# Last batch's cross-tile attention term moved from fp32 to split float32r matmuls, with hand-offs between the scalar, vector and Pool engines

A Trainium2 kernel in raw Bass, reviewed for correctness before it was run.

## The reference

~~~python
import numpy as np
import jax
import jax.numpy as jnp
def _softmax(x, axis=-1):
    return jax.nn.softmax(x, axis=axis)
def _gelu(x):
    return jax.nn.gelu(x, approximate=True)
def _silu(x):
    return jax.nn.silu(x)
def _sigmoid(x):
    return jax.nn.sigmoid(x)
def _layernorm(x, axis=-1, eps=1e-05):
    m = jnp.mean(x, axis=axis, keepdims=True)
    v = jnp.var(x, axis=axis, keepdims=True)
    return (x - m) / jnp.sqrt(v + eps)
def _scatter_add(tgt, idx, src, axis=0):
    return tgt.at[idx].add(src)
def _segment_sum(src, seg, n):
    return jax.ops.segment_sum(src, seg, n)
kernel_name = 'mk_cond_resid_d4_seqx_r4_4c448d'
def setup_inputs(seed: int=0):
    np.random.seed(seed)
    _w = jnp.asarray
    def _rec_inputs():
        import jax
        import jax.numpy as jnp
        _rk = jax.random.key(seed)
        x = -7.109e-05 + 0.9999 * jax.random.normal(jax.random.fold_in(_rk, 1), (4, 512, 256), jnp.float32)
        _lenS = 512 - jax.random.randint(jax.random.fold_in(_rk, 7), (4,), 0, max(1, 512 // 4) + 1, jnp.int32)
        _lenS2 = 512 - jax.random.randint(jax.random.fold_in(_rk, 8), (4,), 0, max(1, 512 // 4) + 1, jnp.int32)
        itok_B_0_8 = jax.random.randint(jax.random.fold_in(_rk, 11), (4,), 0, 9, jnp.int32)
        itok_B_0_7 = jax.random.randint(jax.random.fold_in(_rk, 12), (4,), 0, 8, jnp.int32)
        itok_B_0_2 = jax.random.randint(jax.random.fold_in(_rk, 13), (4,), 0, 3, jnp.int32)
        return (x, itok_B_0_8, itok_B_0_7, itok_B_0_2)
    x, itok_B_0_8, itok_B_0_7, itok_B_0_2 = _rec_inputs()
    def _L0_cond_setup():
        import jax, jax.numpy as jnp
        import numpy as np
        LN_EPS = 1e-05
        key = jax.random.key(seed)
        ks = jax.random.split(key, 8)
        B, S, H, A, L = (32, 512, 256, 64, 10)
        return {'hidden_states': jax.random.normal(ks[0], (B, S, H), dtype=jnp.float32), 'language_ids': jax.random.randint(ks[1], (B,), 0, L, dtype=jnp.int64), 'W1': jax.random.normal(ks[2], (L, H, A), dtype=jnp.float32) * (1.0 / np.sqrt(H)), 'b1': jnp.zeros((L, A), dtype=jnp.float32), 'W2': jax.random.normal(ks[3], (L, A, H), dtype=jnp.float32) * (1.0 / np.sqrt(A)), 'b2': jnp.zeros((L, H), dtype=jnp.float32), 'gamma': jnp.ones((L, H), dtype=jnp.float32), 'beta': jnp.zeros((L, H), dtype=jnp.float32)}
    _L0_cond_all = _L0_cond_setup()
    _L0_cond_in = {k: v for k, v in _L0_cond_all.items() if k in ('W1', 'b1', 'W2', 'b2', 'gamma', 'beta')}
    del _L0_cond_all
    def _L1_cond_setup():
        import jax, jax.numpy as jnp
        import numpy as np
        S, O, H = (8, 256, 256)
        B, N = (32, 128)
        key = jax.random.key(seed)
        k1, k2, k3, k4 = jax.random.split(key, 4)
        x = jax.random.normal(k1, (B, N, H), dtype=jnp.float32)
        subject_id = jax.random.randint(k2, (B,), 0, S)
        wbound = jnp.sqrt(2.0 / 6.0) * jnp.sqrt(3.0 / H)
        weight = jax.random.uniform(k3, (S, O, H), minval=-wbound, maxval=wbound, dtype=jnp.float32)
        bbound = 1.0 / jnp.sqrt(H)
        bias = jax.random.uniform(k4, (S, O), minval=-bbound, maxval=bbound, dtype=jnp.float32)
        return {'x': x, 'subject_id': subject_id, 'weight': weight, 'bias': bias}
    _L1_cond_all = _L1_cond_setup()
    _L1_cond_in = {k: v for k, v in _L1_cond_all.items() if k in ('weight', 'bias')}
    del _L1_cond_all
    def _L2_cond_setup():
        import jax, jax.numpy as jnp
        import numpy as np
        B, S, D, F, E = (8, 256, 256, 1024, 4)
        def _dense(x, wi, wo):
            return jax.nn.relu(x @ wi) @ wo
        key = jax.random.key(seed)
        ks = jax.random.split(key, 10)
        scale = 0.02
        return {'hidden_states': jax.random.normal(ks[0], (B, S, D), jnp.float32), 'type_idx': jax.random.randint(ks[1], (B,), 0, 3, jnp.int32), 'expert_wi': jax.random.normal(ks[2], (E, D, F), jnp.float32) * scale, 'expert_wo': jax.random.normal(ks[3], (E, F, D), jnp.float32) * scale, 'share_wi': jax.random.normal(ks[4], (3, D, F), jnp.float32) * scale, 'share_wo': jax.random.normal(ks[5], (3, F, D), jnp.float32) * scale, 'gate_vecs': jnp.array([[0.22, 0.22, 0.2, 0.2], [0.2, 0.22, 0.22, 0.2], [0.2, 0.2, 0.22, 0.22]], jnp.float32), 'gate_w1': jax.random.normal(ks[6], (4 * D, D), jnp.float32) * scale, 'gate_w2': jax.random.normal(ks[7], (D, 4), jnp.float32) * scale}
    _L2_cond_all = _L2_cond_setup()
    _L2_cond_in = {k: v for k, v in _L2_cond_all.items() if k in ('expert_wi', 'expert_wo', 'share_wi', 'share_wo', 'gate_vecs', 'gate_w1', 'gate_w2')}
    del _L2_cond_all
    def _L3_cond_setup():
        import jax, jax.numpy as jnp
        import numpy as np
        NEG_INF = -1e+30
        key = jax.random.key(seed)
        k1, k2, k3, k4, k5 = jax.random.split(key, 5)
        B, S, D, A = (16, 256, 256, 64)
        hidden = jax.random.normal(k1, (B, S, D), dtype=jnp.float32)
        W1 = jax.random.normal(k2, (D, A), dtype=jnp.float32) / np.sqrt(D)
        b1 = jax.random.normal(k3, (A,), dtype=jnp.float32) * 0.01
        v = jax.random.normal(k4, (A,), dtype=jnp.float32) / np.sqrt(A)
        prompt_type_ids = jax.random.randint(k5, (B,), 0, 3, dtype=jnp.int32)
        return {'hidden': hidden, 'W1': W1, 'b1': b1, 'v': v, 'prompt_type_ids': prompt_type_ids}
    _L3_cond_all = _L3_cond_setup()
    _L3_cond_in = {k: v for k, v in _L3_cond_all.items() if k in ('W1', 'b1', 'v')}
    del _L3_cond_all
    return {'x': x, 'itok_B_0_8': itok_B_0_8, 'itok_B_0_7': itok_B_0_7, 'itok_B_0_2': itok_B_0_2, 'L0_cond_W1': _L0_cond_in['W1'], 'L0_cond_b1': _L0_cond_in['b1'], 'L0_cond_W2': _L0_cond_in['W2'], 'L0_cond_b2': _L0_cond_in['b2'], 'L0_cond_gamma': _L0_cond_in['gamma'], 'L0_cond_beta': _L0_cond_in['beta'], 'L1_cond_weight': _L1_cond_in['weight'], 'L1_cond_bias': _L1_cond_in['bias'], 'L2_cond_expert_wi': _L2_cond_in['expert_wi'], 'L2_cond_expert_wo': _L2_cond_in['expert_wo'], 'L2_cond_share_wi': _L2_cond_in['share_wi'], 'L2_cond_share_wo': _L2_cond_in['share_wo'], 'L2_cond_gate_vecs': _L2_cond_in['gate_vecs'], 'L2_cond_gate_w1': _L2_cond_in['gate_w1'], 'L2_cond_gate_w2': _L2_cond_in['gate_w2'], 'L3_cond_W1': _L3_cond_in['W1'], 'L3_cond_b1': _L3_cond_in['b1'], 'L3_cond_v': _L3_cond_in['v']}
def reference(x, itok_B_0_8, itok_B_0_7, itok_B_0_2, L0_cond_W1, L0_cond_b1, L0_cond_W2, L0_cond_b2, L0_cond_gamma, L0_cond_beta, L1_cond_weight, L1_cond_bias, L2_cond_expert_wi, L2_cond_expert_wo, L2_cond_share_wi, L2_cond_share_wo, L2_cond_gate_vecs, L2_cond_gate_w1, L2_cond_gate_w2, L3_cond_W1, L3_cond_b1, L3_cond_v):
    import jax
    import jax.numpy as jnp
    def _L0_cond_ref(hidden_states, language_ids, W1, b1, W2, b2, gamma, beta):
        import jax, jax.numpy as jnp
        import numpy as np
        LN_EPS = 1e-05
        w1 = W1[language_ids]
        w2 = W2[language_ids]
        h = jnp.einsum('bsh,bha->bsa', hidden_states, w1) + b1[language_ids][:, None, :]
        h = jax.nn.relu(h)
        adapted = jnp.einsum('bsa,bah->bsh', h, w2) + b2[language_ids][:, None, :]
        x = hidden_states + adapted
        mean = jnp.mean(x, axis=-1, keepdims=True)
        var = jnp.mean(jnp.square(x - mean), axis=-1, keepdims=True)
        normed = (x - mean) * jax.lax.rsqrt(var + LN_EPS)
        return normed * gamma[language_ids][:, None, :] + beta[language_ids][:, None, :]
    def _L1_cond_ref(x, subject_id, weight, bias):
        import jax, jax.numpy as jnp
        import numpy as np
        S, O, H = (8, 256, 256)
        B, N = (32, 128)
        W = weight[subject_id]
        b = bias[subject_id]
        y = jnp.einsum('bnh,boh->bno', x, W) + b[:, None, :]
        return y
    def _L2_cond_ref(hidden_states, type_idx, expert_wi, expert_wo, share_wi, share_wo, gate_vecs, gate_w1, gate_w2):
        import jax, jax.numpy as jnp
        import numpy as np
        B, S, D, F, E = (8, 256, 256, 1024, 4)
        def _dense(x, wi, wo):
            return jax.nn.relu(x @ wi) @ wo
        s0 = _dense(hidden_states, share_wi[0], share_wo[0])
        s1 = _dense(hidden_states, share_wi[1], share_wo[1])
        s2 = _dense(hidden_states, share_wi[2], share_wo[2])
        idx_a = type_idx
        idx_b = type_idx + 1
        out_a = jnp.einsum('bsf,bfd->bsd', jax.nn.relu(jnp.einsum('bsd,bdf->bsf', hidden_states, expert_wi[idx_a])), expert_wo[idx_a])
        out_b = jnp.einsum('bsf,bfd->bsd', jax.nn.relu(jnp.einsum('bsd,bdf->bsf', hidden_states, expert_wi[idx_b])), expert_wo[idx_b])
        p = jax.nn.softmax(gate_vecs / 0.1, axis=-1)
        wa = p[type_idx, idx_a][:, None, None]
        wb = p[type_idx, idx_b][:, None, None]
        expert_out = out_a * wa + out_b * wb
        gi = jnp.concatenate([expert_out[:, 0], s0[:, 0], s1[:, 0], s2[:, 0]], axis=-1)
        g = jax.nn.softmax(jax.nn.relu(gi @ gate_w1) @ gate_w2, axis=-1)
        out = expert_out * g[:, 0, None, None] + s0 * g[:, 1, None, None] + s1 * g[:, 2, None, None] + s2 * g[:, 3, None, None]
        return out
    def _L3_cond_ref(hidden, W1, b1, v, prompt_type_ids):
        import jax, jax.numpy as jnp
        import numpy as np
        NEG_INF = -1e+30
        B, S, D = hidden.shape
        attn_in = jnp.tanh(jnp.einsum('bsd,da->bsa', hidden, W1) + b1)
        scores = jnp.einsum('bsa,a->bs', attn_in, v)
        idx = jnp.arange(S)
        j = idx[:, None]
        l = idx[None, :]
        prefix_m = l <= j
        postfix_m = l >= j
        cloze_m = l != j
        pt = prompt_type_ids[:, None, None]
        mask = jnp.where(pt == 0, prefix_m[None], jnp.where(pt == 1, postfix_m[None], cloze_m[None]))
        masked_scores = jnp.where(mask, scores[:, None, :], NEG_INF)
        p = jax.nn.softmax(masked_scores, axis=-1)
        cnt = jnp.sum(mask, axis=-1).astype(hidden.dtype)
        pooled = jnp.einsum('bjl,bld->bjd', p, hidden) / cnt[..., None]
        return pooled
    x = x + _L0_cond_ref(x, itok_B_0_8, L0_cond_W1, L0_cond_b1, L0_cond_W2, L0_cond_b2, L0_cond_gamma, L0_cond_beta)
    x = x + _L1_cond_ref(x, itok_B_0_7, L1_cond_weight, L1_cond_bias)
    x = x + _L2_cond_ref(x, itok_B_0_2, L2_cond_expert_wi, L2_cond_expert_wo, L2_cond_share_wi, L2_cond_share_wo, L2_cond_gate_vecs, L2_cond_gate_w1, L2_cond_gate_w2)
    x = x + _L3_cond_ref(x, L3_cond_W1, L3_cond_b1, L3_cond_v, itok_B_0_2)
    return x
_drawn_inputs = setup_inputs
def setup_inputs(seed=0):
    import zlib
    import numpy as np
    out = dict(_drawn_inputs(seed))
    spreads = {'L0_cond_b1': (0.0, 0.267),
     'L0_cond_b2': (0.0, 0.1),
     'L0_cond_gamma': (1.0, 0.2),
     'L0_cond_beta': (0.0, 0.1)}
    factors = {'L1_cond_bias': 3.563,
     'L2_cond_expert_wi': 4.949,
     'L2_cond_expert_wo': 4.105,
     'L2_cond_gate_vecs': 44.819,
     'L2_cond_gate_w1': 8.0,
     'L2_cond_gate_w2': 8.0,
     'L3_cond_W1': 13.357,
     'L3_cond_b1': 64.0,
     'L3_cond_v': 3.926}
    for name, (base, spread) in spreads.items():
        noise = np.random.default_rng([zlib.crc32(name.encode()), seed]).standard_normal(out[name].shape)
        drawn = base * np.exp(spread * noise) if base else spread * noise
        out[name] = jnp.asarray(drawn.astype(out[name].dtype))
    for name, factor in factors.items():
        out[name] = (out[name] * factor).astype(out[name].dtype)
    return out
~~~

## The kernel before

This version passed the check below.

Parts that the change does not touch are left out, as marked.

~~~python
from contextlib import ExitStack
import concourse.bass as bass
from concourse import mybir
ALU = mybir.AluOpType
ACT = mybir.ActivationFunctionType
AX = mybir.AxisListType
F32 = mybir.dt.float32
F32R = mybir.dt.float32r
BF16 = mybir.dt.bfloat16
I32 = mybir.dt.int32
P = 128
NEG = -1e30
LN_EPS = 1e-5
GATE_TEMP = 0.1
class Steps:
    def __init__(self, sem, names, first=0):
        self.sem, self.names, self.first = sem, names.split(), first
    def at(self, i, name):
        return i * len(self.names) + (self.names.index(name) + 1 - self.first * len(self.names))
def cond_resid_program(
    nc, x, lang_id, subj_id, type_id,
    L0_W1, L0_b1, L0_W2, L0_b2, L0_gamma, L0_beta,
# ... lines 23 to 25 left out
):
    B, S, D = x.shape
    KD = D // P
    R = S // P
    A = L0_W1.shape[2]
    F = L2_share_wi.shape[2]
    CH = F // P
    NETS = 2 + L2_share_wi.shape[0]
    NG = NETS - 1
    SLOTS = NETS * CH
    PAIRS = SLOTS // 2
    RING = 5
    AHEAD = 3
    HALVES = 2 * NETS
    HP = CH // 4
    NT = L2_gate_vecs.shape[0]
    NE = L2_gate_vecs.shape[1]
    assert 2 * A == P
    assert PAIRS % RING == 0 and HALVES % 2 == 0 and HP == 2
    A_SLOT = dict(xT=24, hid=26, subj_w=27, adapt=28, stats=29, xb=31, norm=30, normT=32, x1_hi=33, x1_lo=35, y=36, base=37)
    GATE_SUM = {23: 0, 27: 1, 38: 2}
    C_SLOT = dict(gate=1, logits=2, gates=3, comb=3, x3_split=7, rows=8, mask=9, val=10, att=10, scores=12, prefix=13, suffix=14,
                  max=15, edge=16, exp=17, split=18, tsum=19, out=21)
    HB = 3
    LAG = HB - 1
    NET_AT = (2, 0, 1, 3, 4)
    GROUP_AT = (0, 1, 1, 2, 3)
    GROUP_FIRST = (0, CH, 3 * CH, 4 * CH)
    GROUP_END = (CH, 3 * CH, 4 * CH, 5 * CH)
    GATE_OF = (1, 0, 2, 3)
    GROUP_BANKS = ((1, 0), (2, 0), (1, 0), (2, 0))
    LATE_TSUM = SLOTS - CH
    HS = S // 2
    HALF0_END = SLOTS - CH // 2 - 1
    END_BASE, END_GATE = SLOTS // 2 + 2, HALF0_END + 2
    WARM_XT, WARM_ADAPT, WARM_SUBJ, WARM_NORM, WARM_HALF = 7, 2, 2, 5, 5
    with ExitStack() as ctx:
        def sb(name, shape, dt=F32):
            return ctx.enter_context(nc.sbuf_tensor(name, shape, dt))
        def psum(name, shape):
            return ctx.enter_context(nc.psum_tensor(name, shape, F32))
        def sem(name):
            return ctx.enter_context(nc.semaphore(name))
# ... lines 69 to 71 left out
        G = 32
# ... lines 73 to 89 left out
        NPAR = 6 + R
# ... lines 91 to 103 left out
        ONE_HI, ONE_LO = A, A + G
# ... lines 105 to 158 left out
        VW = D + 2
        val_hi = sb("val_hi", [P, R, VW], F32R)
        val_lo = sb("val_lo", [P, R, VW], F32R)
        mask = sb("mask", [P, P], BF16)
        shut = sb("shut", [P, R])
        top_min = sb("top_min", [P, R])
        top_max = sb("top_max", [P, R])
        tile_top = sb("tile_top", [P, R])
        below_top = sb("below_top", [P, R])
        own_sel = sb("own_sel", [P, R])
        own_top = sb("own_top", [P, 1])
        w_bias = sb("w_bias", [P, R])
        edge = sb("edge", [P, R])
        EW = P + 1
        edge_st = sb("edge_st", [P, R * EW], F32R)
        edge_diag = sb("edge_diag", [P, R, G])
        tsum = sb("tsum", [P, VW], F32R)
        last_tsum = sb("last_tsum", [G, VW])
        values_end = sb("values_end", [P, R, VW])
        wgt = sb("wgt", [P, 2, S])
        wgt_st = sb("wgt_st", [P, S], F32R)
        prob = sb("prob", [P, 2, S])
        prob_hi = sb("prob_hi", [P, S], F32R)
        prob_lo = sb("prob_lo", [P, S], F32R)
        den = sb("den", [P, R])
        rden = sb("rden", [P, R])
        den_late = sb("den_late", [P, R])
        rden_late = sb("rden_late", [P, R])
        out_rows = sb("out_rows", [P, R, D])
        ps_hid = psum("ps_hid", [P, HB, S])
# ... lines 189 to 210 left out
        p_pe = Steps(sem("p_pe"), "xT0 xT1 hid0 hid1 adapt0 adapt1 subj_wT normT0 normT1 y0 y1")
        p_act = Steps(sem("p_act"), "xhi0 xhi1 hid0 hid1 w2_up hup0 hup1 xb0 xb1 subj_w_hi norm0 norm1 x1hi0 x1hi1")
        p_dve = Steps(sem("p_dve"), "w1_hi xlo0 xlo1 b2_hi b2_lo hhi0 hlo0 hhi1 hlo1 sum0 stats0 aggr0 var_eps0 sum1 norm0 "
                                    "stats1 aggr1 var_eps1 x1T0 norm1 subj_w_lo x1T1 x1lo0 x1lo1")
        p_pool = Steps(sem("p_pool"), "w1_lo w2_hi w2_lo rstd0 shift0 rstd1 shift1")
        gate_sum = Steps(sem("gate_added"), "g0k0 g0k1 g1k0 g1k1 g2k0 g2k1 g3k0 g3k1")
        c_pe = Steps(sem("c_pe"), "gate_h logits rows0 rows1 att score_row tsum out0 out1 out2 out3")
        c_act = Steps(sem("c_act"), "gate_h gate_exp x3hi0 x3hi1 rows0 rows1 att_below att edge wgt exp tsum_hi")
        c_dve = Steps(sem("c_dve"), "gate_max gate_rec gates comb00 comb10 comb01 comb11 comb02 comb12 comb03 comb13 x3lo0 x3lo1 mask "
                                    "val_hi val_lo att_sum att_hi att_lo diag score_col prefix max1 suffix tops top below sel own bias max2 edge_hi edge_lo arg "
                                    "wgt_hi phi plo wgt_lo tsum_lo den0 rden0 out0 out1 den1 rden1 out2 out3")
        e_pe = Steps(sem("e_pe"), "gate_h logits att0 att1 score_row0 score_row1 rows0 rows1 score_col tsum out0 out1 out2 out3")
        e_act = Steps(sem("e_act"), "last0 gate_h gate_exp gated0 gated1 att0 att1 rows0 rows1 score_col edge wgt0 exp0 tsum exp1 wgt1 late2 late3")
        e_dve = Steps(sem("e_dve"), "mask gate_max gate_rec gates comb0 comb1 comb2 comb3 mid last10 last11 ones prefix0 prefix1 suffix1 suffix0 "
                                    "tops top below sel max10 own max20 bias arg0 max11 max21 arg1 late_den0 late_rden0 late_den1 late_rden1 "
                                    "late0 late1 den0 den1 rden01 out0 out1 den2 rden2 out2 den3 rden3 out3")
        e_pool = Steps(sem("e_pool"), "comb0 comb1 late2 late3")
        block = ctx.enter_context(nc.Block())
        def f32(ap):
            return ap.bitcast(F32)
        def c_steps(i, final):
            return (e_pe, e_act, e_dve, 0) if final else (c_pe, c_act, c_dve, i)
        def score_banks(final):
            return (ps_side[:, 0, 0:HS], ps_side[:, 1, 0:HS]) if final else (ps_side[:, 1],)
        def tsum_bank(final):
            return ps_net[0:G, 0, 0:VW] if final else ps_side[:, 0, 0:VW]
        def edge_columns():
            return edge_st[:].rearrange("p (t w) -> p t w", w=EW)
        def tile_cols(t):
            return slice(t * P, (t + 1) * P)
        def pair_to_split(q, last):
            if last and q >= SLOTS - CH - 1:
                return PAIRS - 2 + q - (SLOTS - CH - 1) if q <= SLOTS - CH else None
            return q // 2 + AHEAD - 1 if q % 2 == 0 else None
        def split_by_vector(b, p):
            return b == B - 1 and p >= PAIRS - 2
        def second_slots(q, last):
            if last and q >= SLOTS - CH // 2:
# ... lines 249 to 260 left out
        LATE = B - 2
# ... lines 262 to 264 left out
        def expert_weight(b, net):
            return par[:, b * NPAR + net:b * NPAR + net + 1]
        def out_bank(t, mode):
            if mode == "late":
                return (ps_net[:, 2], ps_net[:, 1], ps_hid[:, 0], ps_hid[:, 1])[t][:, 0:VW]
# ... lines 270 to 362 left out
        def _(pe):
# ... lines 364 to 558 left out
            def tile_sums(i):
                pe.wait_ge(c_dve.sem, c_dve.at(i, "edge_lo"))
                for t in range(R):
                    st = edge_st[:, t * P:(t + 1) * P]
                    mm(tsum_bank(False), st, val_hi[:, t], start=(t == 0), stop=False)
                    last = mm(tsum_bank(False), st, val_lo[:, t], start=False, stop=(t == R - 1))
                last.then_inc(c_pe.sem, 1)
            def pooled(tiles, i, mode):
                pe.wait_ge(c_dve.sem, c_dve.at(i, "tsum_lo"))
                for t in tiles:
                    if tiles[0] == 2 and mode == "loop":
# ... lines 570 to 572 left out
                for t in tiles:
                    mm(out_bank(t, mode), prob_lo[:, tile_cols(t)], val_hi[:, t], start=False, stop=False)
                pe.wait_ge(c_dve.sem, c_dve.at(i, "wgt_lo"))
                for t in tiles:
                    mm(out_bank(t, mode), wgt_st[:, tile_cols(t)], tsum[:], start=False, stop=True).then_inc(c_pe.sem, 1)
            def last_gates(slot):
                if slot == END_GATE:
                    pe.wait_ge(gate_in, 32)
                    pe.wait_ge(gate_sum.sem, gate_sum.at(B - 1, "g2k1"))
                    pe.wait_ge(c_dve.sem, c_dve.at(LATE, "tsum_lo"))
                    pe.wait_ge(e_act.sem, e_act.at(0, "last0"))
                    gate_columns(True).then_inc(e_pe.sem, 1)
                if slot == END_GATE + 1:
                    pe.wait_ge(e_act.sem, e_act.at(0, "gate_h"))
                    gate_logits().then_inc(e_pe.sem, 1)
            def last_attention():
                rows = score_banks(True)
                for h in range(2):
                    for k in range(KD):
                        pe.wait_ge(e_dve.sem, e_dve.at(0, f"last1{k}" if h else "comb3"))
                        last = mm(ps_hid[0:A, h, 0:HS], att_w[:, k], x3T[:, k, rows_half(h)], start=(k == 0), stop=(k == KD - 1))
                    last.then_inc(e_pe.sem, 1)
                for h in range(2):
                    pe.wait_ge(e_act.sem, e_act.at(0, f"att{h}"))
                    mm(rows[h], att_v_bc[0:A], attT[:, rows_half(h)], start=True, stop=True).then_inc(e_pe.sem, 1)
                for h in range(2):
                    transpose_rows(h, ps_hid[:, h]).then_inc(e_pe.sem, 1)
                for t in range(R):
                    last = mm(ps_hid[:, 2, t:t + 1], attT[:, tile_cols(t)], att_v[0:A], start=True, stop=True)
                last.then_inc(e_pe.sem, 1)
                pooled((0, 1), LATE, "late")
                pe.wait_ge(e_act.sem, e_act.at(0, "rows1"))
                pooled((2, 3), LATE, "late")
                pe.wait_ge(e_dve.sem, e_dve.at(0, "ones"))
                pe.wait_ge(e_act.sem, e_act.at(0, "edge"))
                for t in range(R):
                    last = mm(tsum_bank(True), edge_diag[:, t], last_values[:, t], start=(t == 0), stop=(t == R - 1))
                last.then_inc(e_pe.sem, 1)
                for tiles in ((0, 1), (2,), (3,)):
                    last_pooled(tiles)
            def last_pooled(tiles):
                half = tiles[0] // 2
                pe.wait_ge(e_act.sem, e_act.at(0, f"exp{half}"))
                if half:
                    pe.wait_ge(e_dve.sem, e_dve.at(0, "max11"))
                for t in tiles:
                    mm(out_bank(t, "final"), prob[:, 1, tile_cols(t)], last_values[:, t], start=True, stop=False)
                pe.wait_ge(e_act.sem, e_act.at(0, "wgt1" if half else "tsum"))
                for t in tiles:
                    mm(out_bank(t, "final"), wgt[0:G, 1, tile_cols(t)], last_tsum[:], start=False, stop=True).then_inc(e_pe.sem, 1)
            def first_product(b, q, first, halved):
                if first and q < 2:
                    row_product(q, 1).then_inc(hid_done, 1)
                    return
                tiles = chunks(q, halved)
                if len(tiles) == 2 or q % 2 == 0:
                    pe.wait_ge(w_lo_ready, b * PAIRS + tiles[0][0] + 1)
                if not (first and q < HB):
                    pe.wait_ge(hid_lo_ready, b * SLOTS + q - HB + 1)
                for t, (pair, n, rows, cols) in enumerate(tiles):
                    w, c = pair % RING, slice(n * P, (n + 1) * P)
                    dst = ps_hid[:, ring(b, q), cols]
# ... lines 635 to 714 left out
        def _(act):
            fn = nc.scalar.activation
            def stage_a(slot, i, after_c):
# ... lines 718 to 723 left out
                if slot == A_SLOT["hid"]:
                    act.wait_ge(a_pe.sem, a_pe.at(i, "hid"))
                    fn(hT[:], ps_side[A:P, 0], ACT.Copy).then_inc(a_act.sem, 1)
                if slot == A_SLOT["hid"] + 1:
                    act.wait_ge(a_dve.sem, a_dve.at(i, "hid_hi"))
                    fn(hT_both[0:A], f32(hT_hi[0:A]), ACT.Copy).then_inc(a_act.sem, 1)
                if slot == A_SLOT["subj_w"]:
                    act.wait_ge(a_pe.sem, a_pe.at(i, "subj_wT"))
                    fn(subj_wT_hi[:].rearrange("p k d -> p (k d)"), ps_side[:, 1], ACT.Copy).then_inc(a_act.sem, 1)
                if 0 <= slot - A_SLOT["x1_hi"] < KD:
                    k = slot - A_SLOT["x1_hi"]
                    act.wait_ge(a_dve.sem, a_dve.at(i, f"x1T{k}"))
                    fn(opT_hi[:, k], x1T[:, k], ACT.Copy).then_inc(a_act.sem, 1)
            def stage_c(slot, i):
                if slot == C_SLOT["gate"]:
                    gate_hidden(c_pe, c_act, i)
                if slot == C_SLOT["logits"]:
                    act.wait_ge(c_dve.sem, c_dve.at(i, "gate_max"))
                    fn(gate_e[:], ps_side[:, 1, 0:NG], ACT.Exp, bias=neg_gmax[:], accum_out=gate_den[:]).then_inc(c_act.sem, 1)
                if slot == C_SLOT["x3_split"]:
                    for k in range(KD):
                        act.wait_ge(c_dve.sem, c_dve.at(i, f"comb{k}3"))
                        fn(opT_hi[:, k], x3T[:, k], ACT.Copy).then_inc(c_act.sem, 1)
                if 0 <= slot - C_SLOT["rows"] < 2:
                    t = slot - C_SLOT["rows"]
                    act.wait_ge(c_pe.sem, c_pe.at(i, f"rows{t}"))
                    fn(x3_rows[:, 2 * t:2 * t + 2].rearrange("p r d -> p (r d)"), ps_side[:, t], ACT.Copy).then_inc(c_act.sem, 1)
                if slot == C_SLOT["att"]:
                    act.wait_ge(c_pe.sem, c_pe.at(i, "att"))
                    fn(attT[:], ps_side[A:P, 0], ACT.Copy).then_inc(c_act.sem, 1)
                if slot == C_SLOT["att"] + 1:
                    act.wait_ge(c_dve.sem, c_dve.at(i, "att_sum"))
                    fn(attT[:], attT[:], ACT.Tanh).then_inc(c_act.sem, 1)
                attention(slot, i, False)
            def attention(slot, i, final):
                if slot == C_SLOT["exp"]:
                    act.wait_ge(c_dve.sem, c_dve.at(i, "max2"))
                    for t in range(R):
                        last = weight_exp(t, 0)
                    last.then_inc(c_act.sem, 1)
                    act.wait_ge(c_dve.sem, c_dve.at(i, "arg"))
                    for t in range(R):
                        last = prob_exp(t, 0)
                    last.then_inc(c_act.sem, 1)
                if slot == (LATE_TSUM if i == LATE else C_SLOT["tsum"]):
                    tile_sums_copy(c_pe, c_act, i, tsum[:], False)
            def edge_exp(dve_s, act_s, n, dst):
                act.wait_ge(dve_s.sem, dve_s.at(n, "below"))
                fn(dst, below_top[:], ACT.Exp).then_inc(act_s.sem, 1)
            def weight_exp(t, f):
                return fn(wgt[:, f, tile_cols(t)], max_row[:, tile_cols(t)], ACT.Exp, bias=w_bias[:, t:t + 1], scale=-1.0)
            def prob_exp(t, f):
                return fn(prob[:, f, tile_cols(t)], prob[:, f, tile_cols(t)], ACT.Exp, bias=score_col[:, t:t + 1])
            def tile_sums_copy(pe_s, act_s, n, dst, final):
                act.wait_ge(pe_s.sem, pe_s.at(n, "tsum"))
                fn(dst, tsum_bank(final), ACT.Copy).then_inc(act_s.sem, 1)
            def gate_hidden(pe_s, act_s, n):
                act.wait_ge(pe_s.sem, pe_s.at(n, "gate_h"))
                for o in range(KD):
                    last = fn(gate_h[:, o], ps_side[:, 0, o:o + 1].to_broadcast([P, P]), ACT.Relu)
                last.then_inc(act_s.sem, 1)
            def gated(n):
                half = netT[:, n, :, rows_half(1)]
                act.wait_ge(e_dve.sem, e_dve.at(0, "gates"))
                fn(half, half, ACT.Copy, scale=gates[:, GATE_OF[n]:GATE_OF[n] + 1]).then_inc(e_act.sem, 1)
            def last_gates(slot):
                if slot == END_GATE - 1:
                    act.wait_ge(net_chunk_done, (B - 1) * SLOTS + HALF0_END + 1)
                    fn(netT[:, NG - 1, :, 0:HS], ps_net[:, GROUP_BANKS[NG - 1][0]].rearrange("p (k s) -> p k s", k=KD), ACT.Copy).then_inc(e_act.sem, 1)
                    gate_hidden(e_pe, e_act, 0)
                if slot == END_GATE:
                    act.wait_ge(e_dve.sem, e_dve.at(0, "gate_max"))
                    fn(gate_e[:], ps_side[:, 1, 0:NG], ACT.Exp, bias=neg_gmax[:], accum_out=gate_den[:]).then_inc(e_act.sem, 1)
                if slot == END_GATE + 1:
                    gated(1)
            def last_rows():
                for h in range(2):
                    act.wait_ge(e_pe.sem, e_pe.at(0, f"att{h}"))
                    fn(attT[:, rows_half(h)], ps_hid[0:A, h, 0:HS], ACT.Tanh, bias=att_b[:]).then_inc(e_act.sem, 1)
                for h in range(2):
                    act.wait_ge(e_pe.sem, e_pe.at(0, f"rows{h}"))
                    fn(last_values[:, 2 * h:2 * h + 2, 0:D], ps_hid[:, h].rearrange("p (r d) -> p r d", d=D), ACT.Copy).then_inc(e_act.sem, 1)
                act.wait_ge(e_pe.sem, e_pe.at(0, "score_col"))
                fn(score_col[:], ps_hid[:, 2, 0:R], ACT.Copy).then_inc(e_act.sem, 1)
            def late_out():
                act.wait_ge(e_dve.sem, e_dve.at(0, "late_rden1"))
                for t in (2, 3):
                    fn(norm[:, t], out_bank(t, "late")[:, 0:D], ACT.Copy, scale=rden_late[:, t:t + 1]).then_inc(e_act.sem, 1)
            def last_probabilities():
                def weights(h):
                    act.wait_ge(e_dve.sem, e_dve.at(0, "max21" if h else "bias"))
                    for t in (2 * h, 2 * h + 1):
                        last = weight_exp(t, 1)
                    last.then_inc(e_act.sem, 1)
                def probabilities(h):
                    act.wait_ge(e_dve.sem, e_dve.at(0, f"arg{h}"))
                    for t in (2 * h, 2 * h + 1):
                        last = prob_exp(t, 1)
                    last.then_inc(e_act.sem, 1)
                edge_exp(e_dve, e_act, 0, edge_diag[:].rearrange("p t g -> p (t g)")[:, 0:(R - 1) * (G + 1) + 1:G + 1])
                weights(0)
                probabilities(0)
                tile_sums_copy(e_pe, e_act, 0, last_tsum[:], True)
                probabilities(1)
                weights(1)
            def split_weights(b, p, free):
                w, half = p % RING, p // HP
                act.wait_ge(raw_in[half % 2], 32 * ((HALVES // 2) * b + half // 2 + 1))
                if free:
                    act.wait_ge(net_chunk_done, b * SLOTS + 2 * (p - RING) + 2)
                c = slice((p % HP) * 2 * P, (p % HP + 1) * 2 * P)
                fn(wi_hi[:, w], raw_wi[:, half % 2, :, c], ACT.Copy)
                raw, net = raw_wo[:, half % 2, 2 * (p % HP):2 * (p % HP) + 2], NET_AT[half // 2]
                if net < 2:
                    act.wait_ge(mix_ready, 1)
                    fn(wo_hi[:, w], raw, ACT.Copy, scale=expert_weight(b, net))
                    fn(raw, raw, ACT.Copy, scale=expert_weight(b, net)).then_inc(w_hi_ready, 1)
                else:
                    fn(wo_hi[:, w], raw, ACT.Copy).then_inc(w_hi_ready, 1)
            def split_x2(b):
                for k in range(KD):
                    act.wait_ge(a_dve.sem, a_dve.at(b, f"x2T{k}"))
                    fn(x2T_hi[:, k], next_x2T[:, k], ACT.Copy).then_inc(x2_hi_ready, 1)
            def evacuate(b, net):
                act.wait_ge(net_chunk_done, b * SLOTS + GROUP_END[net])
                if net == 0 and b > 0:
                    act.wait_ge(c_dve.sem, c_dve.at(b - 1, "comb13"))
                fn(netT[:, net, 1], ps_net[:, GROUP_BANKS[net][1]], ACT.Copy).then_inc(evac_act.sem, 1)
            def batch(b, first, last):
                for q in range(SLOTS):
                    if not (first and q < HB):
                        act.wait_ge(net_chunk_done, b * SLOTS + q - HB + 1)
                    if last and q == END_GATE + 1:
                        gated(0)
                    act.wait_ge(hid_done, b * SLOTS + q + 1)
                    fn(hid_hi[:, ring(b, q)], ps_hid[:, ring(b, q)], ACT.Relu).then_inc(hid_hi_ready, 1)
                    if first and q == 0:
                        act.wait_ge(par_step, 2)
                        fn(gate_prob[:], gate_prob[:], ACT.Exp, scale=1.0 / GATE_TEMP).then_inc(par_exp_done, 1)
                    if not first and q == C_SLOT["edge"]:
                        edge_exp(c_dve, c_act, b - 1, edge[:])
                    p = pair_to_split(q, last)
                    if p is not None and p < PAIRS and not (first and p < AHEAD):
                        split_weights(b, p, not (first and p < RING))
                    elif p is not None and p >= PAIRS:
                        split_weights(b + 1, p - PAIRS, True)
                    if not first and (not last or q < C_SLOT["out"] or q == LATE_TSUM):
                        stage_c(q, b - 1)
                    if not last:
                        stage_a(q, b + 1, not first)
                    if q - LAG + 1 in GROUP_END:
                        evacuate(b, GROUP_END.index(q - LAG + 1))
                    if last:
# ... lines 877 to 888 left out
            for h in range(2):
                act.wait_ge(p_pe.sem, p_pe.at(0, f"xT{h}"))
                fn(opT_hi[:, :, rows_half(h)], halves(ps_side[:, h]), ACT.Copy).then_inc(p_act.sem, 1)
            net, cols = NET_AT[0] - 2, slice(0, F // 2)
            act.dma_start(raw_wi[:, 0], L2_share_wi[net:net + 1, :, cols].rearrange("o (k p) f -> p (o k) f", p=P)).then_inc(raw_in[0], 16)
            act.dma_start(raw_wo[:, 0], L2_share_wo[net:net + 1, cols].rearrange("o (c p) d -> p (o c) d", p=P)).then_inc(raw_in[0], 16)
            act.wait_ge(b1_in, 16)
            for h in range(2):
                act.wait_ge(p_pe.sem, p_pe.at(0, f"hid{h}"))
                fn(hT[:, rows_half(h)], ps_hid[0:A, h, 0:HS], ACT.Relu, bias=b1[:]).then_inc(p_act.sem, 1)
            act.wait_ge(p_pool.sem, p_pool.at(0, "w2_hi"))
            fn(w2_hi[A:P], f32(w2_hi[0:A]), ACT.Copy).then_inc(p_act.sem, 1)
            for h in range(2):
                act.wait_ge(p_dve.sem, p_dve.at(0, f"hhi{h}"))
                fn(hT_both[0:A, rows_half(h)], f32(hT_hi[0:A, rows_half(h)]), ACT.Copy).then_inc(p_act.sem, 1)
            act.wait_ge(beta_in, 16)
            for h in range(2):
# ... lines 906 to 908 left out
            act.wait_ge(p_pe.sem, p_pe.at(0, "subj_wT"))
            fn(subj_wT_hi[:].rearrange("p k d -> p (k d)"), ps_net[:, 2], ACT.Copy).then_inc(p_act.sem, 1)
            def normalise(h):
                act.wait_ge(p_pool.sem, p_pool.at(0, f"shift{h}"))
# ... lines 913 to 939 left out
        def _(dve):
# ... lines 941 to 1180 left out
            def last_attention():
                rows, par_c = score_banks(True), par_of(B - 1)
                def here(name):
                    dve.wait_ge(e_dve.sem, e_dve.at(0, name))
                def done(ins):
                    ins.then_inc(e_dve.sem, 1)
                for h in range(2):
                    dve.wait_ge(e_pe.sem, e_pe.at(0, f"score_row{h}"))
                    done(prefix_scan(rows[h], rows_half(h), par_c[:, 4:5], prefix_max[:, HS:HS + 1] if h else NEG))
                    here(f"prefix{h}")
# ... lines 1191 to 1197 left out
                here("top")
                dve.wait_ge(e_act.sem, e_act.at(0, "score_col"))
                done(below())
                done(own_select())
# ... lines 1202 to 1209 left out
                done(exponents(rows_half(0), 1))
                done(max_with_prefix(rows[1], rows_half(1), par_c))
                here("max11")
                done(max_with_suffix(rows_half(1)))
                here("max21")
                done(exponents(rows_half(1), 1))
                for half in range(2):
                    t = slice(2 * half, 2 * half + 2)
                    dve.wait_ge(c_pe.sem, c_pe.at(LATE, f"out{2 * half + 1}"))
                    done(divisors((2 * half, 2 * half + 1), "late", par_of(LATE), den_late))
                    here(f"late_den{half}")
                    done(v.reciprocal(rden_late[:, t], den_late[:, t]))
                here("late_rden0")
                for t in (0, 1):
                    done(v.scalar_tensor_tensor(out=norm[:, t], in0=out_bank(t, "late")[:, 0:D], scalar=rden_late[:, t:t + 1], in1=x3_rows[:, t],
                                                op0=ALU.mult, op1=ALU.add))
                def out_tile(t):
                    done(v.scalar_tensor_tensor(out=out_rows[:, t], in0=out_bank(t, "final")[:, 0:D], scalar=rden[:, t:t + 1],
                                                in1=last_values[:, t, 0:D], op0=ALU.mult, op1=ALU.add))
                for t in (0, 1):
                    dve.wait_ge(e_pe.sem, e_pe.at(0, f"out{t}"))
                    done(divisors((t,), "final", par_c, den))
                here("den1")
                done(v.reciprocal(rden[:, 0:2], den[:, 0:2]))
                here("rden01")
                dve.wait_ge(out_stored, 32 * LATE)
                out_tile(0)
                out_tile(1)
                for t in (2, 3):
                    dve.wait_ge(e_pe.sem, e_pe.at(0, f"out{t}"))
                    done(divisors((t,), "final", par_c, den))
                    here(f"den{t}")
                    done(v.reciprocal(rden[:, t:t + 1], den[:, t:t + 1]))
                    here(f"rden{t}")
                    out_tile(t)
            def divisors(tiles, mode, par_c, den):
                if mode == "loop":
                    t = slice(tiles[0], tiles[1] + 1)
                    return v.tensor_tensor(den[:, t], ps_side[:, :, D:D + 1].rearrange("p t o -> p (t o)"),
                                           par_c[:, 6 + tiles[0]:7 + tiles[1]], ALU.mult)
                for t in tiles:
                    last = v.tensor_tensor(den[:, t:t + 1], out_bank(t, mode)[:, D:D + 1], par_c[:, 6 + t:7 + t], ALU.mult)
                return last
            def output(n, i):
                tiles = (2 * n, 2 * n + 1)
                dve.wait_ge(c_pe.sem, c_pe.at(i, f"out{tiles[1]}"))
                divisors(tiles, "loop", par_of(i), den).then_inc(c_dve.sem, 1)
                dve.wait_ge(c_dve.sem, c_dve.at(i, f"den{n}"))
                v.reciprocal(rden[:, 2 * n:2 * n + 2], den[:, 2 * n:2 * n + 2]).then_inc(c_dve.sem, 1)
                dve.wait_ge(c_dve.sem, c_dve.at(i, f"rden{n}"))
                if n == 0 and not (isinstance(i, int) and i == 0):
                    dve.wait_ge(out_stored, 32 * i)
# ... lines 1262 to 1470 left out
            v.memset(f32(val_hi[:, :, D:VW]), 1.0)
            v.memset(f32(val_lo[:, :, D:VW]), 0.0).then_inc(const_step, 1)
            dve.wait_ge(const_step, 2)
            prologue()
# ... lines 1475 to 1481 left out
        def _(pool):
            g = nc.gpsimd
            def stage_a(slot, i):
                if slot == A_SLOT["xT"]:
                    pool.wait_ge(a_dve.sem, a_dve.at(i, "w1_hi"))
                    g.tensor_tensor(side_by_side(w1_st)[1], w1[:], f32(side_by_side(w1_st)[0]), ALU.subtract).then_inc(a_pool.sem, 1)
                    pool.wait_ge(a_dve.sem, a_dve.at(i, "w2_hi"))
                    g.tensor_tensor(w2_lo[0:A], w2[:], f32(w2_hi[0:A]), ALU.subtract).then_inc(a_pool.sem, 1)
                if slot == A_SLOT["stats"]:
                    pool.wait_ge(a_dve.sem, a_dve.at(i, "var_eps"))
                    g.tensor_tensor(rstd[:], var_eps[:], half_pow[:], ALU.pow).then_inc(a_pool.sem, 1)
            def last_rows():
                pool.wait_ge(base_ready, B)
                half = x3T[:, :, rows_half(1)]
                for n in range(NG - 2):
                    if n > 0:
                        pool.wait_ge(e_pool.sem, e_pool.at(0, f"comb{n - 1}"))
                    pool.wait_ge(e_act.sem, e_act.at(0, f"gated{n}"))
                    g.tensor_tensor(half, netT[:, n, :, rows_half(1)], half, ALU.add).then_inc(e_pool.sem, 1)
                for t in (2, 3):
                    pool.wait_ge(e_act.sem, e_act.at(0, f"late{t}"))
                    g.tensor_tensor(norm[:, t], norm[:, t], x3_rows[:, t], ALU.add).then_inc(e_pool.sem, 1)
            def split_weights(b, p):
                w, half = p % RING, p // HP
                pool.wait_ge(w_hi_ready, b * PAIRS + p + 1)
                c = slice((p % HP) * 2 * P, (p % HP + 1) * 2 * P)
                t = slice(2 * (p % HP), 2 * (p % HP) + 2)
                if split_by_vector(b, p):
                    g.tensor_tensor(wi_lo[:, w], raw_wi[:, half % 2, :, c], f32(wi_hi[:, w]), ALU.subtract).then_inc(w_lo_ready, 1)
                    return
                g.tensor_tensor(wi_lo[:, w], raw_wi[:, half % 2, :, c], f32(wi_hi[:, w]), ALU.subtract)
                g.tensor_tensor(wo_lo[:, w], raw_wo[:, half % 2, t], f32(wo_hi[:, w]), ALU.subtract).then_inc(w_lo_ready, 1)
            def batch(b, first, last):
                for q in range(SLOTS):
# ... lines 1516 to 1522 left out
                    if q == (END_BASE if last else A_SLOT["base"]):
                        pool.wait_ge(x2_lo_ready, KD * (b + 1))
                        if not first:
                            pool.wait_ge(c_pe.sem, c_pe.at(b - 1, "rows1"))
                        g.tensor_tensor(x3T[:], f32(x2T_hi[:]), f32(x2T_lo[:]), ALU.add).then_inc(base_ready, 1)
            g.memset(ident[:], 0.0).then_inc(const_ready, 1)
            pool.wait_ge(const_ready, 1)
            g.affine_select(out=ident[:], in_=ident[:], compare_op=ALU.not_equal, fill=1.0, base=0,
                            pattern=[[-1, P]], channel_multiplier=1).then_inc(const_ready, 1)
            g.memset(half_pow[:], -0.5)
            g.iota(jcol_i[:], pattern=[[P, R]], base=0, channel_multiplier=1).then_inc(const_ready, 1)
            pool.wait_ge(const_ready, 3)
            pool.wait_ge(p_dve.sem, p_dve.at(0, "w1_hi"))
            g.tensor_tensor(side_by_side(w1_st)[1], w1[:], f32(side_by_side(w1_st)[0]), ALU.subtract).then_inc(p_pool.sem, 1)
            pool.wait_ge(w2_in, 16)
            g.tensor_copy(w2_hi[0:A], w2[:]).then_inc(p_pool.sem, 1)
            pool.wait_ge(p_pool.sem, p_pool.at(0, "w2_hi"))
            g.tensor_tensor(w2_lo[0:A], w2[:], f32(w2_hi[0:A]), ALU.subtract).then_inc(p_pool.sem, 1)
            for h in range(2):
                rows, r = slice(2 * h, 2 * h + 2), slice(2 * h, 2 * h + 1)
                pool.wait_ge(p_dve.sem, p_dve.at(0, f"var_eps{h}"))
                g.tensor_tensor(rstd[:, rows], var_eps[:, rows], half_pow[:, rows], ALU.pow).then_inc(p_pool.sem, 1)
                pool.wait_ge(p_pool.sem, p_pool.at(0, f"rstd{h}"))
                g.tensor_tensor(neg_shift[:, r], neg_mean[:, r], rstd[:, r], ALU.mult).then_inc(p_pool.sem, 1)
            for p in range(AHEAD):
# ... lines 1548 to 1565 left out
_INS = ["x", "itok_B_0_8", "itok_B_0_7", "itok_B_0_2",
# ... lines 1567 to 1571 left out
def kernel(**inputs):
# ... lines 1573 to 1578 left out
    for name in _INS:
        a = _np.ascontiguousarray(inputs[name])
        arrays[f"in_{name}_dram"] = a
        args.append(nc.dram_tensor(f"in_{name}_dram", a.shape, _mybir.dt.from_np(a.dtype), kind="ExternalInput").ap())
    shape = inputs["x"].shape
    args.append(nc.dram_tensor("out_0_dram", shape, _mybir.dt.float32, kind="ExternalOutput").ap())
# ... lines 1585 to 1588 left out
~~~

## The change

In the tail of the last batch, the product of tile weights and tile sums ran as a slow fp32 matmul over 32 partitions. The change stacks three 32-partition groups instead, so that one float32r matmul over 96 partitions adds hi·hi, hi·lo and lo·hi. `edge_diag` becomes wide enough to replicate each tile sum into all three groups. The scalar engine then writes the rounded weights and sums, Pool writes the weight remainder, and the vector engine writes the sum remainder. The last two output tiles are also handled as a pair, with one reciprocal per half.

~~~diff
--- before.py
+++ after.py
@@ -170,11 +170,10 @@
         w_bias = sb("w_bias", [P, R])
         edge = sb("edge", [P, R])
         EW = P + 1
         edge_st = sb("edge_st", [P, R * EW], F32R)
-        edge_diag = sb("edge_diag", [P, R, G])
+        edge_diag = sb("edge_diag", [P, R * (3 * G + 1)])
         tsum = sb("tsum", [P, VW], F32R)
-        last_tsum = sb("last_tsum", [G, VW])
         values_end = sb("values_end", [P, R, VW])
         wgt = sb("wgt", [P, 2, S])
         wgt_st = sb("wgt_st", [P, S], F32R)
         prob = sb("prob", [P, 2, S])
@@ -219,22 +218,22 @@
         c_dve = Steps(sem("c_dve"), "gate_max gate_rec gates comb00 comb10 comb01 comb11 comb02 comb12 comb03 comb13 x3lo0 x3lo1 mask "
                                     "val_hi val_lo att_sum att_hi att_lo diag score_col prefix max1 suffix tops top below sel own bias max2 edge_hi edge_lo arg "
                                     "wgt_hi phi plo wgt_lo tsum_lo den0 rden0 out0 out1 den1 rden1 out2 out3")
         e_pe = Steps(sem("e_pe"), "gate_h logits att0 att1 score_row0 score_row1 rows0 rows1 score_col tsum out0 out1 out2 out3")
-        e_act = Steps(sem("e_act"), "last0 gate_h gate_exp gated0 gated1 att0 att1 rows0 rows1 score_col edge wgt0 exp0 tsum exp1 wgt1 late2 late3")
+        e_act = Steps(sem("e_act"), "last0 gate_h gate_exp gated0 gated1 att0 att1 rows0 rows1 score_col edge wgt0 wgt_hi0 exp0 tsum exp1 wgt1 wgt_hi1 late2 late3")
         e_dve = Steps(sem("e_dve"), "mask gate_max gate_rec gates comb0 comb1 comb2 comb3 mid last10 last11 ones prefix0 prefix1 suffix1 suffix0 "
-                                    "tops top below sel max10 own max20 bias arg0 max11 max21 arg1 late_den0 late_rden0 late_den1 late_rden1 "
-                                    "late0 late1 den0 den1 rden01 out0 out1 den2 rden2 out2 den3 rden3 out3")
-        e_pool = Steps(sem("e_pool"), "comb0 comb1 late2 late3")
+                                    "tops top below sel max10 own max20 bias arg0 max11 max21 arg1 late_den0 late_rden0 late_den1 late_rden1 tsum_lo "
+                                    "late0 late1 den0 den1 rden0 out0 out1 den2 den3 rden1 out2 out3")
+        e_pool = Steps(sem("e_pool"), "comb0 comb1 wgt_lo0 wgt_lo1 late2 late3")
         block = ctx.enter_context(nc.Block())
         def f32(ap):
             return ap.bitcast(F32)
         def c_steps(i, final):
             return (e_pe, e_act, e_dve, 0) if final else (c_pe, c_act, c_dve, i)
         def score_banks(final):
             return (ps_side[:, 0, 0:HS], ps_side[:, 1, 0:HS]) if final else (ps_side[:, 1],)
         def tsum_bank(final):
-            return ps_net[0:G, 0, 0:VW] if final else ps_side[:, 0, 0:VW]
+            return ps_net[0:3 * G, 0, 0:VW] if final else ps_side[:, 0, 0:VW]
         def edge_columns():
             return edge_st[:].rearrange("p (t w) -> p t w", w=EW)
         def tile_cols(t):
             return slice(t * P, (t + 1) * P)
@@ -605,22 +604,23 @@
                 pooled((2, 3), LATE, "late")
                 pe.wait_ge(e_dve.sem, e_dve.at(0, "ones"))
                 pe.wait_ge(e_act.sem, e_act.at(0, "edge"))
                 for t in range(R):
-                    last = mm(tsum_bank(True), edge_diag[:, t], last_values[:, t], start=(t == 0), stop=(t == R - 1))
+                    last = mm(tsum_bank(True), edge_diag[:, 3 * G * t:3 * G * (t + 1)], last_values[:, t], start=(t == 0), stop=(t == R - 1))
                 last.then_inc(e_pe.sem, 1)
-                for tiles in ((0, 1), (2,), (3,)):
-                    last_pooled(tiles)
-            def last_pooled(tiles):
-                half = tiles[0] // 2
+                for half in range(2):
+                    last_pooled(half)
+            def last_pooled(half):
+                tiles = (2 * half, 2 * half + 1)
                 pe.wait_ge(e_act.sem, e_act.at(0, f"exp{half}"))
                 if half:
                     pe.wait_ge(e_dve.sem, e_dve.at(0, "max11"))
                 for t in tiles:
                     mm(out_bank(t, "final"), prob[:, 1, tile_cols(t)], last_values[:, t], start=True, stop=False)
-                pe.wait_ge(e_act.sem, e_act.at(0, "wgt1" if half else "tsum"))
+                pe.wait_ge(e_dve.sem, e_dve.at(0, "tsum_lo"))
+                pe.wait_ge(e_pool.sem, e_pool.at(0, f"wgt_lo{half}"))
                 for t in tiles:
-                    mm(out_bank(t, "final"), wgt[0:G, 1, tile_cols(t)], last_tsum[:], start=False, stop=True).then_inc(e_pe.sem, 1)
+                    mm(out_bank(t, "final"), wgt_st[0:3 * G, tile_cols(t)], tsum[0:3 * G], start=False, stop=True).then_inc(e_pe.sem, 1)
             def first_product(b, q, first, halved):
                 if first and q < 2:
                     row_product(q, 1).then_inc(hid_done, 1)
                     return
@@ -766,11 +766,11 @@
                         last = prob_exp(t, 0)
                     last.then_inc(c_act.sem, 1)
                 if slot == (LATE_TSUM if i == LATE else C_SLOT["tsum"]):
                     tile_sums_copy(c_pe, c_act, i, tsum[:], False)
-            def edge_exp(dve_s, act_s, n, dst):
+            def edge_exp(dve_s, act_s, n, dst, src):
                 act.wait_ge(dve_s.sem, dve_s.at(n, "below"))
-                fn(dst, below_top[:], ACT.Exp).then_inc(act_s.sem, 1)
+                fn(dst, src, ACT.Exp).then_inc(act_s.sem, 1)
             def weight_exp(t, f):
                 return fn(wgt[:, f, tile_cols(t)], max_row[:, tile_cols(t)], ACT.Exp, bias=w_bias[:, t:t + 1], scale=-1.0)
             def prob_exp(t, f):
                 return fn(prob[:, f, tile_cols(t)], prob[:, f, tile_cols(t)], ACT.Exp, bias=score_col[:, t:t + 1])
@@ -814,17 +814,21 @@
                     act.wait_ge(e_dve.sem, e_dve.at(0, "max21" if h else "bias"))
                     for t in (2 * h, 2 * h + 1):
                         last = weight_exp(t, 1)
                     last.then_inc(e_act.sem, 1)
+                    act.wait_ge(e_act.sem, e_act.at(0, f"wgt{h}"))
+                    act.wait_ge(c_pe.sem, c_pe.at(LATE, "out3"))
+                    fn(wgt_st[0:3 * G, rows_half(h)], wgt[0:3 * G, 1, rows_half(h)], ACT.Copy).then_inc(e_act.sem, 1)
                 def probabilities(h):
                     act.wait_ge(e_dve.sem, e_dve.at(0, f"arg{h}"))
                     for t in (2 * h, 2 * h + 1):
                         last = prob_exp(t, 1)
                     last.then_inc(e_act.sem, 1)
-                edge_exp(e_dve, e_act, 0, edge_diag[:].rearrange("p t g -> p (t g)")[:, 0:(R - 1) * (G + 1) + 1:G + 1])
+                edge_exp(e_dve, e_act, 0, edge_diag[:].rearrange("p (t w) -> p t w", w=3 * G + 1)[:, :, 0:3 * G:G],
+                         below_top[:].rearrange("p (t o) -> p t o", o=1).to_broadcast([P, R, 3]))
                 weights(0)
                 probabilities(0)
-                tile_sums_copy(e_pe, e_act, 0, last_tsum[:], True)
+                tile_sums_copy(e_pe, e_act, 0, tsum[0:3 * G], True)
                 probabilities(1)
                 weights(1)
             def split_weights(b, p, free):
                 w, half = p % RING, p // HP
@@ -860,9 +864,9 @@
                     if first and q == 0:
                         act.wait_ge(par_step, 2)
                         fn(gate_prob[:], gate_prob[:], ACT.Exp, scale=1.0 / GATE_TEMP).then_inc(par_exp_done, 1)
                     if not first and q == C_SLOT["edge"]:
-                        edge_exp(c_dve, c_act, b - 1, edge[:])
+                        edge_exp(c_dve, c_act, b - 1, edge[:], below_top[:])
                     p = pair_to_split(q, last)
                     if p is not None and p < PAIRS and not (first and p < AHEAD):
                         split_weights(b, p, not (first and p < RING))
                     elif p is not None and p >= PAIRS:
@@ -1218,31 +1222,28 @@
                     dve.wait_ge(c_pe.sem, c_pe.at(LATE, f"out{2 * half + 1}"))
                     done(divisors((2 * half, 2 * half + 1), "late", par_of(LATE), den_late))
                     here(f"late_den{half}")
                     done(v.reciprocal(rden_late[:, t], den_late[:, t]))
+                dve.wait_ge(e_act.sem, e_act.at(0, "tsum"))
+                done(v.tensor_tensor(tsum[G:2 * G], tsum_bank(True)[G:2 * G], f32(tsum[G:2 * G]), ALU.subtract))
                 here("late_rden0")
                 for t in (0, 1):
                     done(v.scalar_tensor_tensor(out=norm[:, t], in0=out_bank(t, "late")[:, 0:D], scalar=rden_late[:, t:t + 1], in1=x3_rows[:, t],
                                                 op0=ALU.mult, op1=ALU.add))
                 def out_tile(t):
                     done(v.scalar_tensor_tensor(out=out_rows[:, t], in0=out_bank(t, "final")[:, 0:D], scalar=rden[:, t:t + 1],
                                                 in1=last_values[:, t, 0:D], op0=ALU.mult, op1=ALU.add))
-                for t in (0, 1):
-                    dve.wait_ge(e_pe.sem, e_pe.at(0, f"out{t}"))
-                    done(divisors((t,), "final", par_c, den))
-                here("den1")
-                done(v.reciprocal(rden[:, 0:2], den[:, 0:2]))
-                here("rden01")
                 dve.wait_ge(out_stored, 32 * LATE)
-                out_tile(0)
-                out_tile(1)
-                for t in (2, 3):
-                    dve.wait_ge(e_pe.sem, e_pe.at(0, f"out{t}"))
-                    done(divisors((t,), "final", par_c, den))
-                    here(f"den{t}")
-                    done(v.reciprocal(rden[:, t:t + 1], den[:, t:t + 1]))
-                    here(f"rden{t}")
-                    out_tile(t)
+                for half in range(2):
+                    tiles = (2 * half, 2 * half + 1)
+                    for t in tiles:
+                        dve.wait_ge(e_pe.sem, e_pe.at(0, f"out{t}"))
+                        done(divisors((t,), "final", par_c, den))
+                    here(f"den{tiles[1]}")
+                    done(v.reciprocal(rden[:, 2 * half:2 * half + 2], den[:, 2 * half:2 * half + 2]))
+                    here(f"rden{half}")
+                    for t in tiles:
+                        out_tile(t)
             def divisors(tiles, mode, par_c, den):
                 if mode == "loop":
                     t = slice(tiles[0], tiles[1] + 1)
                     return v.tensor_tensor(den[:, t], ps_side[:, :, D:D + 1].rearrange("p t o -> p (t o)"),
@@ -1497,8 +1498,13 @@
                     if n > 0:
                         pool.wait_ge(e_pool.sem, e_pool.at(0, f"comb{n - 1}"))
                     pool.wait_ge(e_act.sem, e_act.at(0, f"gated{n}"))
                     g.tensor_tensor(half, netT[:, n, :, rows_half(1)], half, ALU.add).then_inc(e_pool.sem, 1)
+                part = slice(2 * G, 3 * G)
+                for h in range(2):
+                    rows = rows_half(h)
+                    pool.wait_ge(e_act.sem, e_act.at(0, f"wgt_hi{h}"))
+                    g.tensor_tensor(wgt_st[part, rows], wgt[part, 1, rows], f32(wgt_st[part, rows]), ALU.subtract).then_inc(e_pool.sem, 1)
                 for t in (2, 3):
                     pool.wait_ge(e_act.sem, e_act.at(0, f"late{t}"))
                     g.tensor_tensor(norm[:, t], norm[:, t], x3_rows[:, t], ALU.add).then_inc(e_pool.sem, 1)
             def split_weights(b, p):
~~~

## The check

The check is the build for the chip, then a run in the instruction-level simulator with its race detector on. The run must end, and the outputs must be finite and agree with the reference within bounds. The ways it can end:

A. it passes
B. a data race: two accesses to the same memory (SBUF, PSUM or DRAM) that nothing orders, a PSUM bank conflict among them
C. a semaphore race: a wait that different increments can meet, or an increment or clear that is not ordered with a wait and can change what the wait sees
D. deadlock or hang: instructions wait on each other for ever, whether the build finds the cycle, the simulator stops, or the run times out
E. NaN or inf turns up in an output or on the way
F. wrong values: finite, but they differ from the reference by more than the check allows
G. a read of memory that was never written or still holds another tile's data, or an access out of bounds
H. the build refuses the kernel: no space, an operand or instruction that the hardware rules do not allow, or a check of the builder such as low-precision accumulation
I. the chip stops the program with an error

## The review, before the run

**Layout of `edge_diag`.** The view uses `w=3 * G + 1` = 97 and takes columns `0:3 * G:G`, which are 0, 32 and 64. The flat position is 97t + 32j = 96t + (t + 32j). Block t, `3 * G * t:3 * G * (t + 1)`, is therefore nonzero at columns t, 32+t and 64+t. The largest index is 3·97+64 = 355, inside 388. Source and destination are both [P, 4, 3]. The zero fill is in an omitted line; an unchanged `edge_diag[:]` memset covers the new shape.

**Algebra.** `wgt_st` groups are hi, hi, lo and `tsum` groups are hi, lo, hi. The sum is hh + hl + lh, and only lo·lo is dropped. Rows above 3 in each group meet zero sums, as before. Groups 1 and 2 need `w_bias` valid on partitions 32 to 95. The loop path contracts `wgt_st[:]` over all 128 partitions using the same `own_select()`, and `weight_exp` writes every partition. The omitted "own" and "bias" lines are an unseen part.

**`wgt_st` and `tsum` reuse.** PE's late product for batch LATE reads both. ACT waits `c_pe.at(LATE, "out3")` in `weights(0)`, before its first overwrite of `wgt_st` and, in program order, before its copy into `tsum`. The vector engine's earlier writes are ordered too, because PE waited on c_dve `tsum_lo` and `wgt_lo` first.

**New producers and consumers.**
- ACT waits on its own `wgt{h}` before copying.
- Pool waits `wgt_hi{h}` before the in-place subtract on 64:96.
- The vector engine waits e_act `tsum` before rewriting `tsum[G:2 * G]`.
- PE waits e_dve `tsum_lo` and e_pool `wgt_lo{half}`, which cover ACT's writes transitively.
- The two halves use disjoint columns of `wgt_st`.

**PSUM.** `ps_net` bank 0 now holds 96 partitions. Its earlier readers finish before `last1k`, which the attention matmuls await. ACT's read and then the vector engine's read of `tsum_bank(True)` are ordered by e_act `tsum`. Half 1 cannot start until half 0 has waited `tsum_lo`, so a final tile reusing that bank is safe. Tile 3's first product no longer waits for `wgt1`. It is still after `max11`, and `tsum_lo` comes after `arg1` in vector-engine order. Tiles 2 and 3 already needed distinct banks, since nothing between them waited for the vector engine's reads of tile 2. The output is 258 columns, within one 512-column bank.

**Counts.**
- ACT emits edge, wgt0, wgt_hi0, exp0, tsum, exp1, wgt1, wgt_hi1, late2, late3, matching the list.
- The vector engine emits late_den/late_rden twice, tsum_lo, late0, late1, then den, den, rden, out, out per half, also matching.
- Pool emits comb0, comb1, wgt_lo0, wgt_lo1, late2, late3.
- Each semaphore has one incrementing engine.

**Deadlock.** ACT's wait on `out3` needs PE's late product, which needs only `rows1` and earlier steps. PE's tsum needs `ones` and `edge`; ACT's copy needs that; `tsum_lo` needs the copy; PE half 0 needs `tsum_lo`. Pool's `wgt_lo1` needs ACT `wgt1`, which needs `max21`, already past. Late2 and late3 follow without feeding back. Moving `out_stored` earlier only waits for batches 0 and 1. No cycle.

**Hardware rules.** Vector-engine operands all start at partition 32, with one PSUM input. Pool's all start at 64, in SBUF only. Every write to `wgt_st` and `tsum` uses the float32r view. The moving width of 258 is even. Each start=True fp32 product is followed by a float32r product into the same fp32 bank. The PSUM page of the Trainium skill says a matmul without the first flag adds where the bit is set, so the mix accumulates.

**Space.** `edge_diag` grows by 1040 bytes per partition and `last_tsum` frees 1032, a net 8 bytes.

**Least trusted:** the unseen replication of `w_bias` on partitions 32 to 95 in the final path, then the unseen zero fill of `edge_diag`.

A 83%, B 4%, C 1%, D 2%, E 1%, F 4%, G 2%, H 3%, I 0%.
Forecast: A.

## The result

The version failed with a data race.

~~~text
RaceCondition: Serialization hazard (Pool instruction with Q7 core 0 reading SBUF partitions 64-79 then Pool instruction with Q7 core 4 reading SBUF partitions 64-79): the earlier instruction is Pool instruction #200 and engine Pool is only synchronized with Pool instructions through #198 when the current instruction issues; two Q7 cores both reading, or both writing, the same 16 SBUF partitions at the same time can corrupt data and hang the Pool engine (seen on trn2 hardware). Make the Pool engine wait for the earlier instruction's completion before it issues the current one.
Earlier instruction:
I-6368 :  PL TensorTensor wait:S[e_act]>=18 out=[dt.float32r@wgt_st_set+33024:[[512, 32], [1, 256]]] in=[dt.float32@wgt_set+66304:[[1024, 32], [1, 256]], dt.float32@wgt_st_set+33024:[[512, 32], [1, 256]]] op=AluOpType.subtract  update:S[e_pool]++1
Current instruction:
I-6370 :  PL TensorTensor wait:S[e_act]>=19 out=[dt.float32@norm_set+512:[[1024, 128], [1, 256]]] in=[dt.float32@norm_set+512:[[1024, 128], [1, 256]], dt.float32@x3_rows_set+512:[[1024, 128], [1, 256]]] op=AluOpType.add  update:S[e_pool]++1
~~~

## The repair

A later version passed the same check. Against the failing version:

~~~diff
--- before.py
+++ after.py
@@ -1498,18 +1498,19 @@
                     if n > 0:
                         pool.wait_ge(e_pool.sem, e_pool.at(0, f"comb{n - 1}"))
                     pool.wait_ge(e_act.sem, e_act.at(0, f"gated{n}"))
                     g.tensor_tensor(half, netT[:, n, :, rows_half(1)], half, ALU.add).then_inc(e_pool.sem, 1)
                 part = slice(2 * G, 3 * G)
                 for h in range(2):
                     rows = rows_half(h)
                     pool.wait_ge(e_act.sem, e_act.at(0, f"wgt_hi{h}"))
                     g.tensor_tensor(wgt_st[part, rows], wgt[part, 1, rows], f32(wgt_st[part, rows]), ALU.subtract).then_inc(e_pool.sem, 1)
+                pool.wait_ge(e_pool.sem, e_pool.at(0, "wgt_lo1"))
                 for t in (2, 3):
                     pool.wait_ge(e_act.sem, e_act.at(0, f"late{t}"))
                     g.tensor_tensor(norm[:, t], norm[:, t], x3_rows[:, t], ALU.add).then_inc(e_pool.sem, 1)
             def split_weights(b, p):
                 w, half = p % RING, p // HP
                 pool.wait_ge(w_hi_ready, b * PAIRS + p + 1)
                 c = slice((p % HP) * 2 * P, (p % HP + 1) * 2 * P)
                 t = slice(2 * (p % HP), 2 * (p % HP) + 2)
                 if split_by_vector(b, p):
~~~

## Why

The message names two Pool instructions that run back to back.

The earlier one is the new subtract for h = 1. `wgt_st_set+33024` is 64·512 + 256, which is partition 64 and column 256. `wgt_set+66304` is 64·1024 + 512 + 256, which is partition 64, second set and column 256. Its wait, `S[e_act]>=18`, is step `wgt_hi1` in the new e_act list. It spans 32 partitions, from `part = slice(2 * G, 3 * G)`.

The current one is the add for t = 2. `norm_set+512` is column 2·256 from partition 0, over 128 partitions. Its wait, `S[e_act]>=19`, is `late2`.

No two of these accesses conflict over bytes: the subtract uses `wgt` and `wgt_st`, the add uses `norm` and `x3_rows`. The conflict is over which Q7 core serves which partitions. The tool says Q7 core 0 reads partitions 64-79 for the subtract, which starts at 64. It says core 4 reads them for the add, which starts at 0. So the core number here counts from the instruction's first partition, and 80-95 go from core 1 to core 5 by the same count.

Pool program order does not separate the two. The Trainium skill's page "GPSIMD Engine Reference" states that consecutive Pool instructions are no barrier between the cores, and that each core goes on to the next instruction once its own share is done. Core 4 has no partitions to serve in a 32-partition subtract, so it may start the add while core 0 is still reading.

Nor does the semaphore separate them. In `late_out`, ACT waits only for `e_dve.at(0, "late_rden1")`. On the vector engine that step comes before `tsum_lo`, and it needs the `c_pe` results of LATE, not `wgt_lo1`. ACT waits for no `wgt_lo` step in any line shown. The only reader shown of the `wgt_lo` steps is PE in `last_pooled`, which neither `late2` nor `late3` waits for. Reaching 19 therefore proves that `wgt_hi1` is done, not the subtract that follows it on Pool.

This fits "only synchronized with Pool instructions through #198". In code order `last_rows` issues comb0, comb1, wgt_lo0, wgt_lo1, late2. If the tool counts just these, #200 is wgt_lo1, #199 is wgt_lo0 and #198 is comb1. The path by which Pool is synchronised with comb1 runs through lines left out.

In the version before, the Pool instructions shown in this tail began at partition 0, so a partition kept the same core from one instruction to the next. The new `part` broke that.

The repair is the single line `pool.wait_ge(e_pool.sem, e_pool.at(0, "wgt_lo1"))`, placed between the two loops. The steps are comb0 1, comb1 2, wgt_lo0 3 and wgt_lo1 4, so it waits for 4. Only Pool increments e_pool in the lines shown, each time through `then_inc` on the instruction itself. Reaching 4 thus means that both subtracts are complete before late2 issues. This orders the accesses and is a cure, not a way to quiet the checker. It adds no cycle: beyond Pool's own program order, wgt_lo1 waits for `wgt_hi1`, which late2 already follows on ACT.

No other line changed between the failing and the passing version. The 96-row product, `edge_diag`, the `tsum` split, the `w_bias` coverage and the new order of divisors and outputs therefore needed no mending for the check to pass. wgt_lo0 followed by wgt_lo1 needs no such wait, since both start at 64 and give each partition the same core.

The evidence does not settle how far the two instructions would overlap in time, or what the wait costs.

## On a chip

The hazard is probably real there: the tool message says that two Q7 cores reading, or writing, the same 16 partitions at once can corrupt data and hang the Pool engine, "seen on trn2 hardware". The Trainium skill's page "GPSIMD Engine Reference" supports the overlap, since its cores run ahead of each other between instructions. This kernel was not run on a chip, and the wait for `late2` might often hide the overlap.

## The review in hindsight

The review looked at the right operands and asked too little about them. "Pool's all start at 64, in SBUF only" was used as a test of legality. That the neighbouring Pool instructions start at 0 was not set against it.

"Pool waits `wgt_hi{h}` before the in-place subtract on 64:96" closed the data dependency coming in. "Late2 and late3 follow without feeding back" closed only the deadlock question. Between them the review did not ask whether Pool instructions on different tensors need more than program order.

The code showed the missing order before any run. Pool waits for `late{t}`, ACT's `late_out` waits for `late_rden1`, and none of these depends on `wgt_lo1`. The second comb step in the same function already waits on Pool's own semaphore, while no such wait stood between `wgt_lo1` and `late2`. The eight independent cores, together with a start partition that moves from 64 to 0, were reason to ask whether a completion wait was needed. That cores count from the instruction's start partition, and that two cores merely reading the same partitions can conflict, became plain from the tool message.

The places it trusted least, `w_bias` on partitions 32 to 95 and the zero fill of `edge_diag`, proved sound: the repaired version passed without touching them. Its counts, layout and algebra also stood.

## What to carry to other kernels

When a change gives Pool an instruction on a partition slice that does not start at 0, list the Pool instructions before and after it that may still be running beside it, not the nearest ones alone, and compare their start partitions. If any of the same partitions pass to another Q7 core, and both instructions read them or both write them, the earlier instruction must be known to be complete before the later one issues, most simply by a Pool wait on its completion semaphore, even when the tensors are unrelated. A wait on another engine helps only if that engine's step itself depends on the completion of the earlier Pool instruction, so follow the chain back before trusting it.
